# Routed-expert stage: the high half of the normalised tokens moves from a GpSimd copy to ScalarE activations that read the transposed tokens in PSUM

A Trainium2 kernel in raw Bass, reviewed for correctness before it was run.

## The reference

~~~python
import numpy as np
import jax
import jax.numpy as jnp
def _softmax(x, axis=-1):
    return jax.nn.softmax(x, axis=axis)
def _gelu(x):
    return jax.nn.gelu(x, approximate=True)
def _silu(x):
    return jax.nn.silu(x)
def _sigmoid(x):
    return jax.nn.sigmoid(x)
def _layernorm(x, axis=-1, eps=1e-05):
    m = jnp.mean(x, axis=axis, keepdims=True)
    v = jnp.var(x, axis=axis, keepdims=True)
    return (x - m) / jnp.sqrt(v + eps)
def _scatter_add(tgt, idx, src, axis=0):
    return tgt.at[idx].add(src)
def _segment_sum(src, seg, n):
    return jax.ops.segment_sum(src, seg, n)
kernel_name = 'mk_xattn_ffn_d1_seqx_r4_01846d'
def setup_inputs(seed: int=0):
    np.random.seed(seed)
    _w = jnp.asarray
    def _rec_inputs():
        import jax
        import jax.numpy as jnp
        _rk = jax.random.key(seed)
        x = -0.0002928 + 1 * jax.random.normal(jax.random.fold_in(_rk, 1), (8, 512, 256), jnp.float32)
        _lenS = 512 - jax.random.randint(jax.random.fold_in(_rk, 7), (8,), 0, max(1, 512 // 4) + 1, jnp.int32)
        _lenS2 = 512 - jax.random.randint(jax.random.fold_in(_rk, 8), (8,), 0, max(1, 512 // 4) + 1, jnp.int32)
        _ctx_1024P = jax.random.normal(jax.random.fold_in(_rk, 11), (8, 16, 256), jnp.float32)
        _ctx_1024c = jax.random.dirichlet(jax.random.fold_in(_rk, 511), 0.3 * jnp.ones((16,), jnp.float32), (8, 512))
        _ctx_1024t = jnp.einsum('bsk,bkd->bsd', _ctx_1024c, _ctx_1024P)
        _ctx_1024t = _ctx_1024t * jax.lax.rsqrt(jnp.mean(jnp.square(_ctx_1024t)) + 1e-12) * 0.953939
        ctx_1024 = -1.39393e-06 + 0.999914 * (_ctx_1024t + 0.3 * jax.random.normal(jax.random.fold_in(_rk, 611), (8, 512, 256), jnp.float32))
        return (x, ctx_1024)
    x, ctx_1024 = _rec_inputs()
    def _L0_xattn_setup():
        import jax, jax.numpy as jnp
        import numpy as np
        B, S, D, NH = (2, 512, 256, 8)
        DH = D // NH
        EPS = 1e-06
        LN_EPS = 1e-05
        def _mlstm_cell(q, k, v, igate_w, igate_b, fgate_w, fgate_b, ln_scale):
            Slen = q.shape[0]
            ifg = jnp.concatenate([q, k, v], axis=-1)
            ig = (ifg @ igate_w.T + igate_b).T
            fg = (ifg @ fgate_w.T + fgate_b).T
            qh = q.reshape(Slen, NH, DH).transpose(1, 0, 2)
            kh = k.reshape(Slen, NH, DH).transpose(1, 0, 2)
            vh = v.reshape(Slen, NH, DH).transpose(1, 0, 2)
            log_f = jax.nn.log_sigmoid(fg)
            cs = jnp.cumsum(log_f, axis=1)
            fg_mat = cs[:, :, None] - cs[:, None, :]
            mask = jnp.tril(jnp.ones((Slen, Slen), dtype=bool))
            log_fg_mat = jnp.where(mask, fg_mat, -jnp.inf)
            log_D = log_fg_mat + ig[:, None, :]
            max_log_D = jnp.max(log_D, axis=-1, keepdims=True)
            D_mat = jnp.exp(log_D - max_log_D)
            qk = jnp.einsum('hsd,htd->hst', qh, kh) / np.sqrt(DH)
            C = qk * D_mat
            normalizer = jnp.maximum(jnp.abs(C.sum(axis=-1, keepdims=True)), jnp.exp(-max_log_D))
            h = jnp.einsum('hst,htd->hsd', C / (normalizer + EPS), vh)
            h = h.transpose(1, 0, 2).reshape(Slen, D)
            mu = h.mean(axis=-1, keepdims=True)
            var = h.var(axis=-1, keepdims=True)
            return (h - mu) / jnp.sqrt(var + LN_EPS) * ln_scale
        key = jax.random.key(seed)
        ks = jax.random.split(key, 8)
        rnd = lambda k, sh, s=1.0: jax.random.normal(k, sh, dtype=jnp.float32) * s
        return {'q': rnd(ks[0], (B, S, D)), 'k': rnd(ks[1], (B, S, D)), 'v': rnd(ks[2], (B, S, D)), 'igate_w': rnd(ks[3], (NH, 3 * D), 0.02), 'igate_b': jnp.linspace(3.0, 6.0, NH, dtype=jnp.float32), 'fgate_w': rnd(ks[4], (NH, 3 * D), 0.02), 'fgate_b': rnd(ks[5], (NH,), 0.3162278), 'ln_scale': jnp.ones((D,), dtype=jnp.float32)}
    _L0_xattn_all = _L0_xattn_setup()
    _L0_xattn_in = {k: v for k, v in _L0_xattn_all.items() if k in ('igate_w', 'igate_b', 'fgate_w', 'fgate_b', 'ln_scale')}
    del _L0_xattn_all
    def _L0_ffn_setup():
        import jax, jax.numpy as jnp
        import numpy as np
        B, T, C = (2, 256, 256)
        H = 1024
        E_R, E_S, K = (8, 2, 2)
        def _rmsnorm(x, g):
            eps = jnp.finfo(x.dtype).eps
            return x * jax.lax.rsqrt(jnp.mean(x * x, axis=-1, keepdims=True) + eps) * g
        def _experts_mlp(x, g, W1, b1, W2, b2):
            xn = _rmsnorm(x, g)
            h = jnp.einsum('btc,ech->bteh', xn, W1) + b1
            h = jax.nn.gelu(h, approximate=False)
            return jnp.einsum('bteh,ehc->btec', h, W2) + b2
        key = jax.random.key(seed)
        ks = jax.random.split(key, 12)
        s = 0.02
        return {'u': jax.random.normal(ks[0], (B, T, C), dtype=jnp.float32), 'g_shared': jnp.ones((C,), jnp.float32), 'W1_s': jax.random.normal(ks[1], (E_S, C, H), jnp.float32) * s, 'b1_s': jax.random.normal(ks[2], (E_S, H), jnp.float32) * s, 'W2_s': jax.random.normal(ks[3], (E_S, H, C), jnp.float32) * s, 'b2_s': jax.random.normal(ks[4], (E_S, C), jnp.float32) * s, 'g_routed': jnp.ones((C,), jnp.float32), 'W1_r': jax.random.normal(ks[5], (E_R, C, H), jnp.float32) * s, 'b1_r': jax.random.normal(ks[6], (E_R, H), jnp.float32) * s, 'W2_r': jax.random.normal(ks[7], (E_R, H, C), jnp.float32) * s, 'b2_r': jax.random.normal(ks[8], (E_R, C), jnp.float32) * s, 'centroids': jax.random.normal(ks[9], (C, E_R), jnp.float32) * s}
    _L0_ffn_all = _L0_ffn_setup()
    _L0_ffn_in = {k: v for k, v in _L0_ffn_all.items() if k in ('g_shared', 'W1_s', 'b1_s', 'W2_s', 'b2_s', 'g_routed', 'W1_r', 'b1_r', 'W2_r', 'b2_r', 'centroids')}
    del _L0_ffn_all
    return {'x': x, 'ctx_1024': ctx_1024, 'L0_xattn_igate_w': _L0_xattn_in['igate_w'], 'L0_xattn_igate_b': _L0_xattn_in['igate_b'], 'L0_xattn_fgate_w': _L0_xattn_in['fgate_w'], 'L0_xattn_fgate_b': _L0_xattn_in['fgate_b'], 'L0_xattn_ln_scale': _L0_xattn_in['ln_scale'], 'L0_ffn_g_shared': _L0_ffn_in['g_shared'], 'L0_ffn_W1_s': _L0_ffn_in['W1_s'], 'L0_ffn_b1_s': _L0_ffn_in['b1_s'], 'L0_ffn_W2_s': _L0_ffn_in['W2_s'], 'L0_ffn_b2_s': _L0_ffn_in['b2_s'], 'L0_ffn_g_routed': _L0_ffn_in['g_routed'], 'L0_ffn_W1_r': _L0_ffn_in['W1_r'], 'L0_ffn_b1_r': _L0_ffn_in['b1_r'], 'L0_ffn_W2_r': _L0_ffn_in['W2_r'], 'L0_ffn_b2_r': _L0_ffn_in['b2_r'], 'L0_ffn_centroids': _L0_ffn_in['centroids']}
def reference(x, ctx_1024, L0_xattn_igate_w, L0_xattn_igate_b, L0_xattn_fgate_w, L0_xattn_fgate_b, L0_xattn_ln_scale, L0_ffn_g_shared, L0_ffn_W1_s, L0_ffn_b1_s, L0_ffn_W2_s, L0_ffn_b2_s, L0_ffn_g_routed, L0_ffn_W1_r, L0_ffn_b1_r, L0_ffn_W2_r, L0_ffn_b2_r, L0_ffn_centroids):
    import jax
    import jax.numpy as jnp
    def _L0_xattn_ref(q, k, v, igate_w, igate_b, fgate_w, fgate_b, ln_scale):
        import jax, jax.numpy as jnp
        import numpy as np
        B, S, D, NH = (2, 512, 256, 8)
        DH = D // NH
        EPS = 1e-06
        LN_EPS = 1e-05
        def _mlstm_cell(q, k, v, igate_w, igate_b, fgate_w, fgate_b, ln_scale):
            Slen = q.shape[0]
            ifg = jnp.concatenate([q, k, v], axis=-1)
            ig = (ifg @ igate_w.T + igate_b).T
            fg = (ifg @ fgate_w.T + fgate_b).T
            qh = q.reshape(Slen, NH, DH).transpose(1, 0, 2)
            kh = k.reshape(Slen, NH, DH).transpose(1, 0, 2)
            vh = v.reshape(Slen, NH, DH).transpose(1, 0, 2)
            log_f = jax.nn.log_sigmoid(fg)
            cs = jnp.cumsum(log_f, axis=1)
            fg_mat = cs[:, :, None] - cs[:, None, :]
            mask = jnp.tril(jnp.ones((Slen, Slen), dtype=bool))
            log_fg_mat = jnp.where(mask, fg_mat, -jnp.inf)
            log_D = log_fg_mat + ig[:, None, :]
            max_log_D = jnp.max(log_D, axis=-1, keepdims=True)
            D_mat = jnp.exp(log_D - max_log_D)
            qk = jnp.einsum('hsd,htd->hst', qh, kh) / np.sqrt(DH)
            C = qk * D_mat
            normalizer = jnp.maximum(jnp.abs(C.sum(axis=-1, keepdims=True)), jnp.exp(-max_log_D))
            h = jnp.einsum('hst,htd->hsd', C / (normalizer + EPS), vh)
            h = h.transpose(1, 0, 2).reshape(Slen, D)
            mu = h.mean(axis=-1, keepdims=True)
            var = h.var(axis=-1, keepdims=True)
            return (h - mu) / jnp.sqrt(var + LN_EPS) * ln_scale
        return jax.vmap(lambda qq, kk, vv: _mlstm_cell(qq, kk, vv, igate_w, igate_b, fgate_w, fgate_b, ln_scale))(q, k, v)
    def _L0_ffn_ref(u, g_shared, W1_s, b1_s, W2_s, b2_s, g_routed, W1_r, b1_r, W2_r, b2_r, centroids):
        import jax, jax.numpy as jnp
        import numpy as np
        B, T, C = (2, 256, 256)
        H = 1024
        E_R, E_S, K = (8, 2, 2)
        def _rmsnorm(x, g):
            eps = jnp.finfo(x.dtype).eps
            return x * jax.lax.rsqrt(jnp.mean(x * x, axis=-1, keepdims=True) + eps) * g
        def _experts_mlp(x, g, W1, b1, W2, b2):
            xn = _rmsnorm(x, g)
            h = jnp.einsum('btc,ech->bteh', xn, W1) + b1
            h = jax.nn.gelu(h, approximate=False)
            return jnp.einsum('bteh,ehc->btec', h, W2) + b2
        h_s = _experts_mlp(u, g_shared, W1_s, b1_s, W2_s, b2_s).sum(axis=-2)
        scores = jax.nn.sigmoid(u @ centroids)
        gpk, i_topk = jax.lax.top_k(scores, K)
        gk = gpk / scores.sum(axis=-1, keepdims=True)
        routed_all = _experts_mlp(u, g_routed, W1_r, b1_r, W2_r, b2_r)
        routed_topk = jnp.take_along_axis(routed_all, i_topk[..., None], axis=2)
        h_r = (gk[..., None] * routed_topk).sum(axis=-2)
        return u + h_s + h_r
    x = x + _L0_xattn_ref(_layernorm(x, axis=-1), ctx_1024, ctx_1024, L0_xattn_igate_w, L0_xattn_igate_b, L0_xattn_fgate_w, L0_xattn_fgate_b, L0_xattn_ln_scale)
    x = x + _L0_ffn_ref(_layernorm(x, axis=-1), L0_ffn_g_shared, L0_ffn_W1_s, L0_ffn_b1_s, L0_ffn_W2_s, L0_ffn_b2_s, L0_ffn_g_routed, L0_ffn_W1_r, L0_ffn_b1_r, L0_ffn_W2_r, L0_ffn_b2_r, L0_ffn_centroids)
    return x
_drawn_inputs = setup_inputs
def setup_inputs(seed=0):
    import zlib
    import numpy as np
    out = dict(_drawn_inputs(seed))
    spreads = {'L0_xattn_ln_scale': (1.0, 0.2),
     'L0_ffn_g_shared': (1.0, 0.6),
     'L0_ffn_g_routed': (1.0, 0.6)}
    factors = {'L0_ffn_b1_s': 8.0,
     'L0_ffn_b2_s': 5.764,
     'L0_ffn_W1_r': 6.353,
     'L0_ffn_b1_r': 8.0,
     'L0_ffn_W2_r': 6.178,
     'L0_ffn_b2_r': 30.548,
     'L0_ffn_centroids': 7.017}
    for name, (base, spread) in spreads.items():
        noise = np.random.default_rng([zlib.crc32(name.encode()), seed]).standard_normal(out[name].shape)
        drawn = base * np.exp(spread * noise) if base else spread * noise
        out[name] = jnp.asarray(drawn.astype(out[name].dtype))
    for name, factor in factors.items():
        out[name] = (out[name] * factor).astype(out[name].dtype)
    return out
~~~

## The kernel before

This version passed the check below.

Parts that the change does not touch are left out, as marked.

~~~python
import concourse.bass as bass
from concourse import mybir
from contextlib import ExitStack
fp32 = mybir.dt.float32
fp32r = mybir.dt.float32r
bf16 = mybir.dt.bfloat16
i32 = mybir.dt.int32
ALU = mybir.AluOpType
ACT = mybir.ActivationFunctionType
AX = mybir.AxisListType
P = 128
LN_EPS = 1e-5
RMS_EPS = 1.1920928955078125e-07
NORM_EPS = 1e-6
MASKED = -1.0e30
def xattn_moe_kernel(nc, x, ctxt, ig_w, ig_b, fg_w, fg_b, ln_scale, g_s, W1_s, b1_s, W2_s, b2_s,
                     g_r, W1_r, b1_r, W2_r, b2_r, centroids, out):
    B, S, D = x.shape
    NH = ig_w.shape[0]
    DH = D // NH
    J = S // P
    KD = D // P
    HG = NH // KD
    NS, _, HID = W1_s.shape
    NE = W1_r.shape[0]
    M = HID // P
    VW = DH + 1
    HW = HG * VW
    PW = 3 * VW
    VPAD = 2
    C = B * J
    T = 256
    TJ = T // P
    TOPK = 2
    NT = (B * S * TOPK + NE * (T - 1)) // T
    NL = B * S // T
    SCALE = float(DH) ** -0.5
    IG, FG, TR = 0, 32, 64
    NR = 3
    HR = NR * NH
    KE = FG + HR
    CAP = B * S
    XW = D + 4
    RT = CAP // T
    xs_dram = nc.dram_tensor("sorted_tokens", [NE * CAP + T, XW], fp32).ap()
# ... lines 46 to 52 left out
    with whole:
        def sb(stack, name, shape, dt=fp32):
            return stack.enter_context(nc.sbuf_tensor(name, shape, dt))
        def sem(name):
            return whole.enter_context(nc.semaphore(name))
        psum = [whole.enter_context(nc.psum_tensor(f"bank{i}", [P, 512], fp32)) for i in range(8)]
        ident = sb(whole, "ident", [P, P])
        tile_expert = sb(whole, "tile_expert", [P, NT], i32)
        tile_at = sb(whole, "tile_at", [P, NT], i32)
        pad_token = sb(whole, "pad_token", [P, NT, TJ])
        stage_a = ExitStack()
        A = lambda name, shape, dt=fp32: sb(stage_a, name, shape, dt)
# ... lines 65 to 78 left out
        WN = KD * HID
# ... lines 80 to 109 left out
        NPAIR = J * (J - 1) // 2
# ... lines 111 to 126 left out
        NHB = 3
        LAG = 2
# ... lines 129 to 132 left out
        JE = J * NE
# ... lines 134 to 152 left out
        limits = A("limits", [P, RT])
        numbers = A("numbers", [P, NT])
        expert_no = A("expert_no", [P, NE])
        spot = hn[:, :, :, :].rearrange("p j h e -> p (j h e)")
        zeros = base[:, :, :].rearrange("p j d -> p (j d)")[:, 0:XW]
        s_load = sem("s_load")
        LOADS = 3 + 4 * NR + 3 * NS
# ... lines 160 to 164 left out
        with nc.Block() as block:
# ... lines 166 to 189 left out
            @block.gpsimd
            def _(pool):
                nc.gpsimd.memset(ident[:, :], 0.0)
                nc.gpsimd.memset(negsel[:, :], 0.0)
# ... lines 194 to 208 left out
                nc.gpsimd.iota(limits[:, :], pattern=[[T, RT]], base=0, channel_multiplier=0,
                               allow_small_or_imprecise_dtypes=True)
                nc.gpsimd.iota(numbers[:, :], pattern=[[1, NT]], base=0, channel_multiplier=0,
                               allow_small_or_imprecise_dtypes=True)
                nc.gpsimd.iota(expert_no[:, :], pattern=[[1, NE]], base=0, channel_multiplier=0,
# ... lines 214 to 221 left out
                nc.gpsimd.memset(eps[:, 1:2], RMS_EPS).then_inc(s_const, 1)
                pool.wait_ge(s_const, 1)
                nc.gpsimd.affine_select(out=ident[:, :], in_=ident[:, :], compare_op=ALU.not_equal, fill=1.0,
                                        base=0, pattern=[[-1, P]], channel_multiplier=1)
# ... lines 226 to 239 left out
                nc.gpsimd.memset(exp_lhs[0:HR, :], 1.0).then_inc(s_const, 1)
                pool.wait_ge(s_const, 2)
                for r in range(1, NR):
                    nc.gpsimd.affine_select(out=negsel[:, :], in_=negsel[:, :], compare_op=ALU.not_equal, fill=-1.0,
                                            base=-r * NH, pattern=[[-1, NH]], channel_multiplier=1)
                    nc.gpsimd.affine_select(out=pick_row[:, :], in_=pick_row[:, :], compare_op=ALU.not_equal, fill=1.0,
                                            base=-FG - r * NH, pattern=[[-1, NH]], channel_multiplier=1
                                            ).then_inc(s_const, 1)
                    pool.wait_ge(s_const, 2 + r)
                nc.gpsimd.affine_select(out=headmask[:, :], in_=headmask[:, :], compare_op=ALU.is_ge, fill=0.0,
                                        base=DH - 1, pattern=[[DH, HG]], channel_multiplier=-1)
                nc.gpsimd.affine_select(out=blockmask[:, :, :], in_=blockmask[:, :, :], compare_op=ALU.is_ge,
                                        fill=0.0, base=DH - 1, pattern=[[DH, HG], [0, VW]], channel_multiplier=-1)
                nc.gpsimd.tensor_copy(identb[:, :], ident[:, :])
                pool.wait_ge(s_wls, NS)
                nc.gpsimd.memset(spare[:, 0:J * NH * P], 0.0).then_inc(s_const, 1)
                pool.wait_ge(s_const, 5)
                for j in range(J):
                    last = nc.gpsimd.tensor_copy(exp_rhs[FG:KE, j, :, :],
# ... lines 259 to 316 left out
        OWN_FRONT, OWN_BACK, OWN_ROUTE = 25, 51, 21
        U = NS * M
        NW = (J - 1) * (J - 1) * NH
        ORDER = "S 0 H 0 U A 1 U F 1 U Q 2 U F 2 B U P 3 U 3 D U G T E U T U T U R V U V U V U R U W U X C U".split()
# ... lines 321 to 365 left out
        with nc.Block() as block:
# ... lines 367 to 382 left out
            @block.gpsimd
            def _(pool):
                def values(b):
                    pool.wait_ge(s_c, 16 * b + 16)
                    pool.wait_ge(qcT_ready, J * b + J)
                    nc.gpsimd.tensor_copy(vaug[:, :, 0:NH, 0:DH], cb[:, :, :].rearrange("p j (h e) -> p j h e", e=DH)
                                          ).then_inc(vaug_ready, 1)
# ... lines 390 to 393 left out
                def weighted(b):
                    pool.wait_ge(eexp_ready, b + 1)
                    pool.wait_ge(vaug_ready, b + 1)
                    n = 0
                    for j in range(J - 1):
# ... lines 399 to 404 left out
                def scatter(b):
                    pool.wait_ge(slots_ready, b + 1)
                    if b == 0:
                        pool.wait_ge(s_fill, 16)
                    for j in range(J):
                        for k in range(TOPK):
# ... lines 411 to 417 left out
                for b in range(B):
                    scatter(b)
                    if b + 2 < B:
                        values(b + 2)
                        weighted(b + 2)
                pool.wait_ge(s_scat, 16 * TOPK * J * B)
            @block.scalar
            def _(sc):
                def front(b):
# ... lines 427 to 436 left out
                    own.done(nc.scalar.activation(f[:, 0, :], att_bank[3][FG:KE, :], ACT.Abs,
                                                  bias=fg_bias[FG:KE, :]))
                    own.done(nc.scalar.activation(f[:, 1, :], f[:, 0, :], ACT.Exp, scale=-1.0))
                    nc.scalar.activation(f[:, 0, :], f[:, 1, :], ACT.Ln, bias=1.0).then_inc(logsig_ready, 1)
                    own.end()
# ... lines 442 to 478 left out
                def route(b):
                    sc.wait_ge(logit_read, b + 1)
                    nc.scalar.activation(prob[:, :, :], logits[:, :, :], ACT.Exp, scale=-1.0).then_inc(minus_exp, 1)
                    yield
                    yield
# ... lines 484 to 498 left out
            def _(dve):
# ... lines 500 to 735 left out
                def tables():
# ... lines 737 to 748 left out
                    own.done(nc.vector.tensor_tensor_scan(ends, zcol[:, :].to_broadcast([P, NE]), ntile, 0.0, ALU.add, ALU.add))
                    owner = spot[:, 256:256 + NT * NE].rearrange("p (n e) -> p n e", e=NE)
                    begun = spot[:, 640:640 + NT * NE].rearrange("p (n e) -> p n e", e=NE)
                    own_n, past, at = spot[:, 192:192 + NT], spot[:, 64:64 + NT], spot[:, 128:128 + NT]
                    own.done(tt(owner, numbers[:, :].unsqueeze(2).to_broadcast([P, NT, NE]),
                                ends.unsqueeze(1).to_broadcast([P, NT, NE]), ALU.is_ge))
                    nc.vector.tensor_reduce(own_n, owner, AX.X, ALU.add)
                    own.done(tt(begun, owner, ntile.unsqueeze(1).to_broadcast([P, NT, NE]), ALU.mult))
                    own.done(nc.vector.tensor_reduce(past, begun, AX.X, ALU.add))
                    own.done(stt(at, own_n, float(RT), numbers[:, :], ALU.mult, ALU.add))
# ... lines 759 to 761 left out
                    nc.vector.tensor_copy(tile_expert[:, :], own_n)
                    tt(owner, own_n.unsqueeze(2).to_broadcast([P, NT, NE]),
                       expert_no[:, :].unsqueeze(1).to_broadcast([P, NT, NE]), ALU.is_equal)
                    col, diag = spot[0:TJ * NE, 40:41], spot[0:TJ * NE, 48:48 + TJ * NE]
                    dve.wait_ge(absent_turned, 1)
# ... lines 767 to 777 left out
                    for h in range(TJ):
                        own.done(tt(begun, owner, least[:, h:h + 1, :].to_broadcast([P, NT, NE]), ALU.mult))
                        own.done(nc.vector.tensor_reduce(pad_token[:, :, h], begun, AX.X, ALU.add))
                    own.end()
# ... lines 782 to 784 left out
            def _(pe):
                mm, tr = nc.tensor.matmul, nc.tensor.transpose
                def front(b):
# ... lines 788 to 790 left out
                    pe.wait_ge(s_c, 16 * b + 16)
                    if not (isinstance(b, int) and b == 0):
                        pe.wait_ge(hn_ready, J * b)
                    if b > 1:
# ... lines 795 to 815 left out
                def back(b):
                    pe.wait_ge(wv_ready, b + 1)
                    if not (isinstance(b, int) and b == 0):
                        pe.wait_ge(logit_read, b)
                    for g in range(KD):
# ... lines 821 to 828 left out
                    for j in range(J):
                        cj = slice(j * P, (j + 1) * P)
                        if j > 0:
                            pe.wait_ge(hn_ready, J * b + j)
                        if j == 3 and b > 0:
                            pe.wait_ge(counts_read, b)
                        for g in range(KD):
# ... lines 836 to 850 left out
                        if j > 0:
                            for g in range(KD):
                                mm(att_bank[0][:, g * HW:(g + 1) * HW], qcT[:, g, cj], state[:, g, j - 1, :],
                                   start=True, stop=True)
                        pe.wait_ge(ct_ready, J * b + j + 1)
                        vflat = vaug[:, j, :, :].rearrange("p h e -> p (h e)")
                        for h in range(NH):
                            last = mm(att_bank[2 + h // HG][:, (h % HG) * PW:(h % HG + 1) * PW], ct[:, h, :],
                                      vflat[:, h * VW:h * VW + PW], start=True, stop=True)
                        last.then_inc(pv_done, 1)
                        yield
                    for _ in range(6):
                        yield
                    pe.wait_ge(un_ready, b + 1)
                    for k in range(KD):
                        for j in range(J):
                            last = tr(att_bank[k][:, j * P:(j + 1) * P], un[:, j, k * P:(k + 1) * P], ident[:, :])
                    last.then_inc(unT_done, 1)
                    yield
                    pe.wait_ge(unT_ready, b + 1)
                    for j in range(J):
                        for k in range(KD):
                            last = mm(att_bank[2][:, j * NE:(j + 1) * NE], unT[:, k, j * P:(j + 1) * P], cent[:, k, :],
                                      start=k == 0, stop=k == KD - 1)
                    last.then_inc(logit_done, 1)
                    yield
                def second(b, k):
                    pe.wait_ge(hlo_ready, U * b + k + 1)
                    e, m = k // M, k % M
                    wsl = slice(WN + m * D, WN + (m + 1) * D)
                    for j in range(J):
                        for t, (h, w) in enumerate(((hhi, whs), (hhi, wls), (hlo, whs))):
                            last = mm(down_bank[j // 2][:, (j % 2) * D:(j % 2 + 1) * D],
                                      h[:, k % NHB, j * P:(j + 1) * P], w[:, e, wsl],
                                      start=k == 0 and t == 0 and j % 2 == 0, stop=k == U - 1 and t == 2,
                                      skip_group_check=True)
                    last.then_inc(unit_done, 1)
                def unit(b, k):
                    if k == 0:
                        pe.wait_ge(xls_ready, b + 1)
                    if k >= 2:
                        pe.wait_ge(gelu_done, U * b + k - 1)
                    e, m = k // M, k % M
                    for c in range(KD):
                        wsl = slice(c * HID + m * P, c * HID + (m + 1) * P)
                        for t, (w, x_) in enumerate(((whs, xhs), (whs, xls), (wls, xhs))):
                            last = mm(up_bank[k % 2][:, :], w[:, e, wsl], x_[:, c, :],
                                      start=c == 0 and t == 0, stop=c == KD - 1 and t == 2)
                    last.then_inc(up_done, 1)
                    if k >= LAG:
                        second(b, k - LAG)
                    if k == U - 1:
                        for late in range(U - LAG, U):
                            second(b, late)
                def route(b):
                    yield
                    yield
                    pe.wait_ge(picked, b + 1)
                    cb1 = att_bank[1]
                    mm(cb1[:, 0:JE], tri[:, :], sel[:, :], start=True, stop=False, skip_group_check=True)
                    for j in range(1, J):
                        mm(cb1[:, j * NE:JE], ones[:, :], sel[:, 0:JE - j * NE], start=False, stop=j == J - 1,
                           skip_group_check=True)
                    for j in range(J):
                        last = mm(cb1[:, JE:JE + NE], ones[:, :], sel[:, j * NE:(j + 1) * NE], start=False,
                                  stop=j == J - 1, skip_group_check=True)
                    last.then_inc(counted, 1)
                    yield
                    pe.wait_ge(counts_read, b + 1)
                    for j in range(J):
                        last = tr(cb1[0:NE, j * P:(j + 1) * P], gate8[:, j * NE:(j + 1) * NE], ident[:, :])
                    last.then_inc(gT_done, 1)
                    yield
                    pe.wait_ge(gT_ready, b + 1)
                    pe.wait_ge(s_b2, 32)
                    for j in range(J):
                        mm(down_bank[j // 2][:, (j % 2) * D:(j % 2 + 1) * D], gT[:, j * P:(j + 1) * P], b2aug,
                           start=False, stop=False, skip_group_check=True)
                    if b == B - 1:
                        pe.wait_ge(absent_ready, 1)
                        tr(cb1[0:TJ * NE, 0:P], spot[:, 0:TJ * NE], ident[:, :]).then_inc(absent_turned, 1)
                        pe.wait_ge(absent_least, 1)
                        mm(cb1[:, P:P + TJ * NE], ones8[:, :], spot[0:TJ * NE, 48:48 + TJ * NE], start=True, stop=True
                           ).then_inc(absent_spread, 1)
                    yield
                passes(pe, {"front": front, "back": back, "unit": unit, "hand_over": lambda b: None,
                            "base": lambda b: None, "finish": lambda b: None, "route": route})
        stage_a.close()
        stage_c = ExitStack()
        NHB = 8
        LAG = 4
        Cc = lambda name, shape, dt=fp32: sb(stage_c, name, shape, dt)
        PIECE = 2 * WN // M
        NP1 = WN // PIECE
        gr_col = Cc("gr_col", [P, KD])
        raw = [Cc(f"raw_{i}", [P, 2 * WN]) for i in range(2)]
        whi = [Cc(f"whi_{i}", [P, 2 * WN], fp32r) for i in range(2)]
        wlo = [Cc(f"wlo_{i}", [P, 2 * WN], fp32r) for i in range(2)]
        b1 = [Cc(f"b1_{i}", [P, M]) for i in range(2)]
        xt = [Cc(f"xt_{i}", [P, TJ, XW]) for i in range(2)]
        NG = 4
        gate = [Cc(f"gate_{i}", [P, TJ]) for i in range(NG)]
        token = [Cc(f"token_{i}", [P, TJ], i32) for i in range(NG)]
        tokf = Cc("tokf", [P, TJ])
        padf = Cc("padf", [P, TJ])
        xT = Cc("xT", [P, KD, T])
        xhi = [Cc(f"xhi_{i}", [P, KD, T], fp32r) for i in range(2)]
        xlo = [Cc(f"xlo_{i}", [P, KD, T], fp32r) for i in range(2)]
        hraw = Cc("hraw", [P, NHB, T])
        hhi = Cc("hhi", [P, NHB, T], fp32r)
        hlo = Cc("hlo", [P, NHB, T], fp32r)
        yt = [Cc(f"yt_{i}", [P, TJ, D]) for i in range(2)]
        s_gr = sem("s_gr")
        t_x = [sem(f"t_x{i}") for i in range(2)]
        t_w1 = [sem(f"t_w1{i}") for i in range(2)]
        t_w2 = [sem(f"t_w2{i}") for i in range(2)]
        t_b1 = [sem(f"t_b1{i}") for i in range(2)]
        t_whi, t_wpool, t_wlo = sem("t_whi"), sem("t_wpool"), sem("t_wlo")
        t_tr, t_xraw, t_xhi, t_xlo = sem("t_tr"), sem("t_xraw"), sem("t_xhi"), sem("t_xlo")
        t_up, t_gelu, t_hhi, t_hlo, t_step = (sem(n) for n in ("t_up", "t_gelu", "t_hhi", "t_hlo", "t_step"))
        t_y = sem("t_y")
        t_meta, t_own, t_acc = sem("t_meta"), sem("t_own"), sem("t_acc")
        w1_v = W1_r.rearrange("e (k p) h -> e p k h", p=P)
        w2_v = W2_r.rearrange("e (m p) d -> e p m d", p=P)
        b1_v = b1_r.rearrange("e (m p) -> e p m", p=P)
        YB = TJ * D // 512
        NU = 4 // YB
        y_bank = [psum[NU + i * YB:NU + (i + 1) * YB] for i in range(2)]
        x_bank = psum[6:8]
        BY_POOL = (3, 7)
        def piece_of(m):
            return (m - LAG) % M, m >= LAG
        XSTEP = 3
        with nc.Block() as block:
            @block.sync
            def _(sp):
                with nc.allow_non_contiguous_dma(reason="a column per half"):
                    sp.dma_start(gr_col[:, :], g_r.rearrange("(k p) -> p k", p=P)).then_inc(s_gr, 16)
                def body(n, i, r):
                    e = sp.value_load(tile_expert[0:1, n:n + 1], min_val=0, max_val=NE - 1)
                    at = sp.value_load(tile_at[0:1, n:n + 1], min_val=0, max_val=NE * RT)
                    if n > 1:
                        sp.wait_ge(t_wlo, M * (n - 1))
                        sp.wait_ge(t_tr, n - 1)
                        sp.wait_ge(t_meta, n - 1)
                    sp.dma_start(xt[i][:, :, :], xs_v[bass.ds(at, 1)].rearrange("n p j d -> (n p) j d")).then_inc(t_x[i], 16)
                    sp.dma_start(raw[i][:, 0:WN].rearrange("p (k h) -> p k h", k=KD),
                                 w1_v[bass.ds(e, 1)].rearrange("e p k h -> (e p) k h")).then_inc(t_w1[i], 16)
                    sp.dma_start(raw[i][:, WN:2 * WN].rearrange("p (m d) -> p m d", m=M),
                                 w2_v[bass.ds(e, 1)].rearrange("e p m d -> (e p) m d")).then_inc(t_w2[i], 16)
                    if n > 1:
                        sp.wait_ge(t_gelu, M * (n - 1))
                    with nc.allow_non_contiguous_dma(reason="a bias column per hidden chunk"):
                        sp.dma_start(b1[i][:, :], b1_v[bass.ds(e, 1)].rearrange("e p m -> (e p) m")).then_inc(t_b1[i], 16)
                for n in range(NT):
                    body(n, n % 2, n // 2)
            @block.tensor
            def _(pe):
                def transposes(n, i, r):
                    pe.wait_ge(t_x[i], 16 * r + 16)
                    if n > 0:
                        pe.wait_ge(t_xraw, n)
                    for k in range(KD):
                        for j in range(TJ):
                            last = nc.tensor.transpose(x_bank[k][:, j * P:(j + 1) * P], xt[i][:, j, 2 + k * P:2 + (k + 1) * P],
                                                       ident[:, :])
                    last.then_inc(t_tr, 1)
                def second(n, i, m):
                    if m % 2 == 0:
                        pe.wait_ge(t_hhi, (M * n + m) // 2 + 1)
                        pe.wait_ge(t_hlo, (M * n + m) // 2 + 1)
                        pe.wait_ge(t_wlo, M * n + NP1 + m // 2 + 1)
                    if m == 0 and n > 1:
                        pe.wait_ge(t_y, n - 1)
                    h = m % NHB
                    wsl = slice(WN + m * D, WN + (m + 1) * D)
                    for j in range(TJ):
                        for t, (l, w) in enumerate(((hhi, whi), (hhi, wlo), (hlo, whi))):
                            last = nc.tensor.matmul(
                                y_bank[i][j * D // 512][:, (j * D) % 512:(j * D) % 512 + D], l[:, h, j * P:(j + 1) * P],
                                w[i][:, wsl], start=m == 0 and t == 0 and (j * D) % 512 == 0,
                                stop=m == M - 1 and t == 2, skip_group_check=True)
                    last.then_inc(t_step, 1)
                def body(n, i, r):
                    if n == 0:
                        transposes(0, 0, 0)
                    pe.wait_ge(t_xhi, n + 1)
                    pe.wait_ge(t_xlo, n + 1)
                    pe.wait_ge(t_wlo, M * n + NP1)
                    for m in range(M):
                        if not (n == 0 and m < NU):
                            pe.wait_ge(t_gelu, M * n + m - NU + 1)
                        ub = psum[m % NU]
                        for k in range(KD):
                            wsl = slice(k * HID + m * P, k * HID + (m + 1) * P)
                            for t, (w, x_) in enumerate(((whi, xhi), (whi, xlo), (wlo, xhi))):
                                last = nc.tensor.matmul(ub[:, 0:T], w[i][:, wsl], x_[i][:, k, :],
                                                        start=k == 0 and t == 0, stop=k == KD - 1 and t == 2)
                        last.then_inc(t_up, 1)
                        if m == XSTEP and n < NT - 1:
                            transposes(n + 1, 1 - i, r + i)
                        if m >= LAG:
                            second(n, i, m - LAG)
                        elif n > 0:
                            second(n - 1, 1 - i, M - LAG + m)
                    if n == NT - 1:
                        for m in range(M - LAG, M):
                            second(n, i, m)
                for n in range(NT):
                    body(n, n % 2, n // 2)
            @block.scalar
            def _(sc):
                def weights(n, i, r, m):
                    if m == 0:
                        sc.wait_ge(t_w1[i], 16 * r + 16)
                    if m == NP1:
                        sc.wait_ge(t_w2[i], 16 * r + 16)
                    if n > 1 and m == 0:
                        sc.wait_ge(t_step, M * (n - 1))
                    if m in BY_POOL:
                        return
                    psl = slice(m * PIECE, (m + 1) * PIECE)
                    nc.scalar.copy(whi[i][:, psl], raw[i][:, psl]).then_inc(t_whi, 1)
                def output(n, i, r):
                    sc.wait_ge(t_step, M * n + M)
                    sc.wait_ge(t_meta, n + 1)
                    if n > 1:
                        sc.wait_ge(t_acc, 16 * TJ * (n - 1))
                    for j in range(TJ):
                        last = nc.scalar.activation(yt[i][:, j, :], y_bank[i][j * D // 512][:, (j * D) % 512:(j * D) % 512 + D],
                                                    ACT.Copy, scale=gate[n % NG][:, j:j + 1])
                    last.then_inc(t_y, 1)
                def body(n, i, r):
                    if n == 0:
                        for m in range(M - LAG):
                            weights(0, 0, 0, m)
                    sc.wait_ge(t_b1[i], 16 * r + 16)
                    for m in range(M):
                        sc.wait_ge(t_up, M * n + m + 1)
                        if not (n == 0 and m < NHB):
                            sc.wait_ge(t_step, M * n + m - NHB + 1)
                        nc.scalar.activation(hraw[:, m % NHB, :], psum[m % NU][:, 0:T], ACT.Gelu,
                                             bias=b1[i][:, m:m + 1]).then_inc(t_gelu, 1)
                        if m % 2:
                            h = m % NHB
                            sc.wait_ge(t_gelu, M * n + m + 1)
                            nc.scalar.copy(hhi[:, h - 1:h + 1, :], hraw[:, h - 1:h + 1, :]).then_inc(t_hhi, 1)
                        if m == LAG and n > 0:
                            output(n - 1, 1 - i, r - 1 + i)
                        piece, ahead = piece_of(m)
                        if not ahead:
                            weights(n, i, r, piece)
                        elif n < NT - 1:
                            weights(n + 1, 1 - i, r + i, piece)
                    if n == NT - 1:
                        output(n, i, r)
                for n in range(NT):
                    body(n, n % 2, n // 2)
            @block.vector
            def _(dve):
                dve.wait_ge(s_gr, 16)
                def weights(n, i, m):
                    if m in BY_POOL:
                        dve.wait_ge(t_wpool, len(BY_POOL) * n + BY_POOL.index(m) + 1)
                    else:
                        dve.wait_ge(t_whi, (M - len(BY_POOL)) * n + m + 1 - sum(q < m for q in BY_POOL))
                    psl = slice(m * PIECE, (m + 1) * PIECE)
                    nc.vector.tensor_tensor(wlo[i][:, psl], raw[i][:, psl], whi[i][:, psl].bitcast(fp32),
                                            ALU.subtract).then_inc(t_wlo, 1)
                def tokens(n, i):
                    dve.wait_ge(t_tr, n + 1)
                    if n > 0:
                        dve.wait_ge(t_xlo, n)
                    for k in range(KD):
                        last = nc.vector.tensor_scalar(xT[:, k, :], x_bank[k][:, 0:T], gr_col[:, k:k + 1], None, ALU.mult)
                    last.then_inc(t_xraw, 1)
                def tokens_low(n, i):
                    dve.wait_ge(t_xhi, n + 1)
                    nc.vector.tensor_tensor(xlo[i][:, :, :], xT[:, :, :], xhi[i][:, :, :].bitcast(fp32),
                                            ALU.subtract).then_inc(t_xlo, 1)
                def owners(n, i):
                    dve.wait_ge(t_tr, n + 1)
                    if n >= NG:
                        dve.wait_ge(t_acc, 16 * TJ * (n - NG + 1))
                    x_, f = xt[i], XW - 1
                    nc.vector.tensor_tensor(gate[n % NG][:, :].unsqueeze(2), x_[:, :, 0:1], x_[:, :, f:f + 1], ALU.add)
                    nc.vector.tensor_tensor(tokf[:, :].unsqueeze(2), x_[:, :, 1:2], x_[:, :, f - 1:f], ALU.add).then_inc(t_own, 1)
                    dve.wait_ge(t_own, 2 * n + 1)
                    nc.vector.scalar_tensor_tensor(padf[:, :], tokf[:, :], 0.0, pad_token[:, n, :],
                                                   ALU.is_equal, ALU.mult).then_inc(t_own, 1)
                    dve.wait_ge(t_own, 2 * n + 2)
                    nc.vector.scalar_tensor_tensor(token[n % NG][:, :], tokf[:, :], -1.0, padf[:, :], ALU.add, ALU.add
                                                   ).then_inc(t_meta, 1)
                def body(n, i, r):
                    if n == 0:
                        tokens(0, 0)
                        tokens_low(0, 0)
                        for m in range(M - LAG):
                            weights(0, 0, m)
                        owners(0, 0)
                    for m in range(M):
                        if m % 2:
                            h = m % NHB
                            dve.wait_ge(t_hhi, (M * n + m) // 2 + 1)
                            nc.vector.tensor_tensor(hlo[:, h - 1:h + 1, :], hraw[:, h - 1:h + 1, :],
                                                    hhi[:, h - 1:h + 1, :].bitcast(fp32), ALU.subtract).then_inc(t_hlo, 1)
                        piece, ahead = piece_of(m)
                        if not ahead:
                            weights(n, i, piece)
                        elif n < NT - 1:
                            weights(n + 1, 1 - i, piece)
                        if n < NT - 1:
                            if m == XSTEP:
                                tokens(n + 1, 1 - i)
                            if m == M - 2:
                                tokens_low(n + 1, 1 - i)
                            if m == M - 1:
                                owners(n + 1, 1 - i)
                for n in range(NT):
                    body(n, n % 2, n // 2)
            @block.gpsimd
            def _(pool):
                def weights(n, i, r, m):
                    pool.wait_ge(t_w1[i] if m < NP1 else t_w2[i], 16 * r + 16)
                    if n > 1:
                        pool.wait_ge(t_step, M * (n - 1))
                    psl = slice(m * PIECE, (m + 1) * PIECE)
                    nc.gpsimd.tensor_copy(whi[i][:, psl], raw[i][:, psl]).then_inc(t_wpool, 1)
                def tokens(n, i):
                    if n > 1:
                        pool.wait_ge(t_up, M * (n - 1))
                    pool.wait_ge(t_xraw, n + 1)
                    nc.gpsimd.tensor_copy(xhi[i][:, :, :], xT[:, :, :]).then_inc(t_xhi, 1)
                def add_up(n, i):
                    pool.wait_ge(t_y, n + 1)
                    pool.wait_ge(t_meta, n + 1)
                    if n > 0:
                        pool.wait_ge(t_acc, 16 * TJ * n)
                    for j in range(TJ):
                        nc.gpsimd.indirect_dma_start(
                            out=out_r, out_offset=bass.IndirectOffsetOnAxis(ap=token[n % NG][:, j:j + 1], axis=0),
                            in_=yt[i][:, j, :], in_offset=None, compute_op=ALU.add).then_inc(t_acc, 16)
                def body(n, i, r):
                    if n == 0:
                        tokens(0, 0)
                        weights(0, 0, 0, BY_POOL[0])
                        weights(0, 0, 0, BY_POOL[1])
                    if n < NT - 1:
                        tokens(n + 1, 1 - i)
                        weights(n + 1, 1 - i, r + i, BY_POOL[0])
                    if n > 0:
                        add_up(n - 1, 1 - i)
                    if n < NT - 1:
                        weights(n + 1, 1 - i, r + i, BY_POOL[1])
                    else:
                        add_up(n, i)
                for n in range(NT):
                    body(n, n % 2, n // 2)
                pool.wait_ge(t_acc, 16 * TJ * NT)
        stage_c.close()
_INS = ['x', 'ctx_1024', 'L0_xattn_igate_w', 'L0_xattn_igate_b', 'L0_xattn_fgate_w', 'L0_xattn_fgate_b',
        'L0_xattn_ln_scale', 'L0_ffn_g_shared', 'L0_ffn_W1_s', 'L0_ffn_b1_s', 'L0_ffn_W2_s', 'L0_ffn_b2_s',
        'L0_ffn_g_routed', 'L0_ffn_W1_r', 'L0_ffn_b1_r', 'L0_ffn_W2_r', 'L0_ffn_b2_r', 'L0_ffn_centroids']
def kernel(**inputs):
    import numpy as _np
    import concourse.bacc as _bacc
    from concourse import mybir as _mybir
    from concourse.bass_utils import run_bass_kernel_spmd as _run
    nc = _bacc.Bacc("TRN2", target_bir_lowering=False, num_devices=1)
    arrays, args = {}, []
    for name in _INS:
        a = _np.ascontiguousarray(inputs[name])
        arrays[f"in_{name}_dram"] = a
        args.append(nc.dram_tensor(f"in_{name}_dram", a.shape, _mybir.dt.from_np(a.dtype), kind="ExternalInput").ap())
    o = nc.dram_tensor("out_0_dram", inputs['x'].shape, _mybir.dt.float32, kind="ExternalOutput").ap()
    xattn_moe_kernel(nc, *args, o)
    r = _run(nc, [arrays], core_ids=[0])
    return r.results[0]["out_0_dram"]
~~~

## The change

The change takes the token split off GpSimd, which shares SBUF ports with VectorE and also issues the scatter-add DMAs. ScalarE now forms `xhi` directly from `x_bank` with one scaled Copy per 128-column chunk, using `gr_col` as the per-partition scale, so it no longer waits for VectorE to finish `xT`. VectorE still builds `xT` and subtracts `xhi` to obtain `xlo`. The tensor engine gains a wait so that it does not overwrite the transposed tokens before ScalarE has read them.

~~~diff
--- before.py
+++ after.py
@@ -1009,8 +1009,9 @@
                 def transposes(n, i, r):
                     pe.wait_ge(t_x[i], 16 * r + 16)
                     if n > 0:
                         pe.wait_ge(t_xraw, n)
+                        pe.wait_ge(t_xhi, n)
                     for k in range(KD):
                         for j in range(TJ):
                             last = nc.tensor.transpose(x_bank[k][:, j * P:(j + 1) * P], xt[i][:, j, 2 + k * P:2 + (k + 1) * P],
                                                        ident[:, :])
@@ -1070,8 +1071,15 @@
                     if m in BY_POOL:
                         return
                     psl = slice(m * PIECE, (m + 1) * PIECE)
                     nc.scalar.copy(whi[i][:, psl], raw[i][:, psl]).then_inc(t_whi, 1)
+                def tokens(n, i):
+                    if n == 0:
+                        sc.wait_ge(s_gr, 16)
+                    sc.wait_ge(t_tr, n + 1)
+                    for k in range(KD):
+                        last = nc.scalar.activation(xhi[i][:, k, :], x_bank[k][:, 0:T], ACT.Copy, scale=gr_col[:, k:k + 1])
+                    last.then_inc(t_xhi, 1)
                 def output(n, i, r):
                     sc.wait_ge(t_step, M * n + M)
                     sc.wait_ge(t_meta, n + 1)
                     if n > 1:
@@ -1081,8 +1089,9 @@
                                                     ACT.Copy, scale=gate[n % NG][:, j:j + 1])
                     last.then_inc(t_y, 1)
                 def body(n, i, r):
                     if n == 0:
+                        tokens(0, 0)
                         for m in range(M - LAG):
                             weights(0, 0, 0, m)
                     sc.wait_ge(t_b1[i], 16 * r + 16)
                     for m in range(M):
@@ -1094,8 +1103,10 @@
                         if m % 2:
                             h = m % NHB
                             sc.wait_ge(t_gelu, M * n + m + 1)
                             nc.scalar.copy(hhi[:, h - 1:h + 1, :], hraw[:, h - 1:h + 1, :]).then_inc(t_hhi, 1)
+                        if m == XSTEP and n < NT - 1:
+                            tokens(n + 1, 1 - i)
                         if m == LAG and n > 0:
                             output(n - 1, 1 - i, r - 1 + i)
                         piece, ahead = piece_of(m)
                         if not ahead:
@@ -1175,13 +1186,8 @@
                     if n > 1:
                         pool.wait_ge(t_step, M * (n - 1))
                     psl = slice(m * PIECE, (m + 1) * PIECE)
                     nc.gpsimd.tensor_copy(whi[i][:, psl], raw[i][:, psl]).then_inc(t_wpool, 1)
-                def tokens(n, i):
-                    if n > 1:
-                        pool.wait_ge(t_up, M * (n - 1))
-                    pool.wait_ge(t_xraw, n + 1)
-                    nc.gpsimd.tensor_copy(xhi[i][:, :, :], xT[:, :, :]).then_inc(t_xhi, 1)
                 def add_up(n, i):
                     pool.wait_ge(t_y, n + 1)
                     pool.wait_ge(t_meta, n + 1)
                     if n > 0:
@@ -1191,13 +1197,11 @@
                             out=out_r, out_offset=bass.IndirectOffsetOnAxis(ap=token[n % NG][:, j:j + 1], axis=0),
                             in_=yt[i][:, j, :], in_offset=None, compute_op=ALU.add).then_inc(t_acc, 16)
                 def body(n, i, r):
                     if n == 0:
-                        tokens(0, 0)
                         weights(0, 0, 0, BY_POOL[0])
                         weights(0, 0, 0, BY_POOL[1])
                     if n < NT - 1:
-                        tokens(n + 1, 1 - i)
                         weights(n + 1, 1 - i, r + i, BY_POOL[0])
                     if n > 0:
                         add_up(n - 1, 1 - i)
                     if n < NT - 1:
~~~

## The check

The check is the build for the chip, then a run in the instruction-level simulator with its race detector on. The run must end, and the outputs must be finite and agree with the reference within bounds. The ways it can end:

A. it passes
B. a data race: two accesses to the same memory (SBUF, PSUM or DRAM) that nothing orders, a PSUM bank conflict among them
C. a semaphore race: a wait that different increments can meet, or an increment or clear that is not ordered with a wait and can change what the wait sees
D. deadlock or hang: instructions wait on each other for ever, whether the build finds the cycle, the simulator stops, or the run times out
E. NaN or inf turns up in an output or on the way
F. wrong values: finite, but they differ from the reference by more than the check allows
G. a read of memory that was never written or still holds another tile's data, or an access out of bounds
H. the build refuses the kernel: no space, an operand or instruction that the hardware rules do not allow, or a check of the builder such as low-precision accumulation
I. the chip stops the program with an error

## The review, before the run

Sizes: M = 8, KD = 2, TJ = 2, LAG = 4, NU = 4, XSTEP = 3, NP1 = 4, NT = 39. The up banks are psum[0:4], `y_bank` is psum[4] and psum[5], and `x_bank` is psum[6:8].

**`xT`, written and read by VectorE.** This place deserves the least trust.
- `tokens` writes `xT` with two `tensor_scalar` ops and raises `t_xraw`. `tokens_low` reads `xT` after only `dve.wait_ge(t_xhi, n + 1)`.
- Before, `t_xhi` came from GpSimd behind `pool.wait_ge(t_xraw, n + 1)`. VectorE's wait on `t_xhi` therefore also proved that its own writes of `xT` had landed.
- Now ScalarE raises `t_xhi` after `sc.wait_ge(t_tr, n + 1)` alone, and `t_xraw` is not in that chain. The only remaining waiter on `t_xraw` is PE, in the next tile's `transposes`.
- For tile 0 the two functions run back to back. `t_xhi` = 1 follows from `s_gr` and `t_tr` = 1, so nothing orders the `xT` write before the read.
- Later tiles put `tokens(n+1)` at m = 3 and `tokens_low(n+1)` at m = 6. The waits between are `t_hhi` ≥ 4n+3 at m = 5 and some `t_whi` counts.
- Behind them PE has needed at most `t_wlo` ≥ 8n+5. VectorE reaches 8n+8 before `tokens(n+1)`, so no path comes back from the write.
- The Trainium skill page "VectorE: DVE Perf Modes" says the pipeline drain does not make a same-engine read-after-write safe. The kernel follows that rule elsewhere: `dve.wait_ge(t_own, 2 * n + 1)`, `sc.wait_ge(t_gelu, M * n + m + 1)` and the `own.done` chains.

**`x_bank`, psum[6] and psum[7].**
- PE writes it. VectorE and ScalarE both read it, each released by the same `t_tr` ≥ n+1, in the same k order and over all partitions. Nothing orders the two readers.
- The skill page "PSUM — Partial Sum Buffer" reports that ScalarE and VectorE reads of one bank and quadrant collide even when both are reads. This is a second hazard if the detector checks bank conflicts between readers.
- PE against both readers is safe through `t_xraw` ≥ n and the added `pe.wait_ge(t_xhi, n)`.

**`xhi` reuse.** `tokens(n+1)` writes `xhi[1-i]`, last read by tile n-1's up matmuls, which are finished at `t_up` = 8n. ScalarE has already waited for `t_up` ≥ 8n+4 at m = 3. Safe.

**`xlo` reuse.** VectorE's `t_xhi` wait carries that same `t_up` wait. Safe.

**`xT` reuse.** `dve.wait_ge(t_xlo, n)` precedes each rewrite, and GpSimd no longer reads `xT`. Safe.

**Counts.** `t_xhi` rises once per tile, 39 times, only from ScalarE. PE and VectorE wait for n+1, and `transposes` waits for n. No mixed incrementers.

**Deadlock.** ScalarE at m = 3 needs `t_tr` = n+2. PE issues those transposes right after up chunk 3, and they need `t_xraw` = n+1, `t_xhi` = n+1 and the `xt` load. The load needs `t_wlo` ≥ 8n, `t_tr` ≥ n and `t_meta` ≥ n for n ≥ 1, all reached earlier. Tile 0 needs only `s_gr` and the first load. No cycle.

**GpSimd.** `weights` keeps its `t_step` and DMA waits, and `add_up` keeps its waits on `t_y`, `t_meta` and `t_acc`. Removing `tokens` loses no guard there.

**Operands and initialisation.** ScalarE already runs Copy with a [P, 1] scale in `output` and already writes fp32r through `nc.scalar.copy`. `gr_col` is guarded by `s_gr` on ScalarE. Both chunks of `xhi` are written in full.

**Numerics.** Both engines form the same fp32 product. `xlo` subtracts the rounded `xhi`, so the split still sums to `xT`.

The suspicion about `xT` is not closed by any line, and the shared bank read is a second open one. Both are unordered accesses.

Chances: A 11%, B 82%, C 1%, D 1%, E 1%, F 1%, G 1%, H 1%, I 1%.

Forecast: B

## The result

The version failed with a data race.

~~~text
PsumBankConflict: PSUM bank conflict (core 0): Activation READ(bank6) and the earlier DVE READ(bank6) both use PSUM bank 6, partitions 0-31, and nothing orders them: the earlier instruction is DVE instruction #1611 and engine Activation is only synchronized with DVE instructions through #1610. Two engines may not access one 2048-byte PSUM bank within the same 32-partition quadrant at the same time, reads included and whether or not their bytes overlap (here partitions 0-127 on DVE and 0-127 on Activation): the bank is one single-ported RAM per partition and the hardware does not arbitrate. On trn2 the NEFF runs to completion and NRT reports TRAINIUM_NC_ERROR_TYPE_PSUM_COLLISION (NRT_EXEC_COMPLETED_WITH_ERR, code 1004), a colliding read can return corrupted data and a colliding Activation or DVE write is mostly dropped; measured for every pairing of a PE write, an Activation read or write and a DVE read or write in one block, clean across quadrants and across banks. Order the two with a semaphore wait, or put them on different banks. (neuron-cc's scheduler fences such pairs, in a pass concourse does not run; Tile serializes the accesses to each PSUM bank.)
Prior Instruction I-16578 : DVE TensorScalarPtr wait:S[t_tr]>=1 out=[dt.float32@xT_set:[[512, 128], [1, 256]]] in=[dt.float32@bank6_set:[[512, 128], [1, 256]], dt.float32@gr_col_set:[[2, 128], [1, 1]]] op0=AluOpType.mult reverse0=False op1=AluOpType.bypass reverse1=False apply_transpose=False is_tensor_scalar_addr=False is_scalar_tensor_tensor=False is_tensor_tensor_scan=False negate_second_output=False 
Current Instruction I-14637 : ACT Activation wait:S[t_tr]>=1 out=[dt.float32r@xhi_0_set:[[512, 128], [1, 256]]] in=[dt.float32@bank6_set:[[512, 128], [1, 256]], 0, dt.float32@gr_col_set:[[2, 128], [1, 1]], 0] func=ActivationFunctionType.Copy 
~~~

## The repair

A later version passed the same check. Against the failing version:

~~~diff
--- before.py
+++ after.py
@@ -1004,19 +1004,18 @@
                         sp.dma_start(b1[i][:, :], b1_v[bass.ds(e, 1)].rearrange("e p m -> (e p) m")).then_inc(t_b1[i], 16)
                 for n in range(NT):
                     body(n, n % 2, n // 2)
             @block.tensor
             def _(pe):
                 def transposes(n, i, r):
                     pe.wait_ge(t_x[i], 16 * r + 16)
                     if n > 0:
                         pe.wait_ge(t_xraw, n)
-                        pe.wait_ge(t_xhi, n)
                     for k in range(KD):
                         for j in range(TJ):
                             last = nc.tensor.transpose(x_bank[k][:, j * P:(j + 1) * P], xt[i][:, j, 2 + k * P:2 + (k + 1) * P],
                                                        ident[:, :])
                     last.then_inc(t_tr, 1)
                 def second(n, i, m):
                     if m % 2 == 0:
                         pe.wait_ge(t_hhi, (M * n + m) // 2 + 1)
                         pe.wait_ge(t_hlo, (M * n + m) // 2 + 1)
@@ -1067,24 +1066,20 @@
                     if m == NP1:
                         sc.wait_ge(t_w2[i], 16 * r + 16)
                     if n > 1 and m == 0:
                         sc.wait_ge(t_step, M * (n - 1))
                     if m in BY_POOL:
                         return
                     psl = slice(m * PIECE, (m + 1) * PIECE)
                     nc.scalar.copy(whi[i][:, psl], raw[i][:, psl]).then_inc(t_whi, 1)
                 def tokens(n, i):
-                    if n == 0:
-                        sc.wait_ge(s_gr, 16)
-                    sc.wait_ge(t_tr, n + 1)
-                    for k in range(KD):
-                        last = nc.scalar.activation(xhi[i][:, k, :], x_bank[k][:, 0:T], ACT.Copy, scale=gr_col[:, k:k + 1])
-                    last.then_inc(t_xhi, 1)
+                    sc.wait_ge(t_xraw, n + 1)
+                    nc.scalar.copy(xhi[i][:, :, :], xT[:, :, :]).then_inc(t_xhi, 1)
                 def output(n, i, r):
                     sc.wait_ge(t_step, M * n + M)
                     sc.wait_ge(t_meta, n + 1)
                     if n > 1:
                         sc.wait_ge(t_acc, 16 * TJ * (n - 1))
                     for j in range(TJ):
                         last = nc.scalar.activation(yt[i][:, j, :], y_bank[i][j * D // 512][:, (j * D) % 512:(j * D) % 512 + D],
                                                     ACT.Copy, scale=gate[n % NG][:, j:j + 1])
                     last.then_inc(t_y, 1)
@@ -1098,19 +1093,19 @@
                         sc.wait_ge(t_up, M * n + m + 1)
                         if not (n == 0 and m < NHB):
                             sc.wait_ge(t_step, M * n + m - NHB + 1)
                         nc.scalar.activation(hraw[:, m % NHB, :], psum[m % NU][:, 0:T], ACT.Gelu,
                                              bias=b1[i][:, m:m + 1]).then_inc(t_gelu, 1)
                         if m % 2:
                             h = m % NHB
                             sc.wait_ge(t_gelu, M * n + m + 1)
                             nc.scalar.copy(hhi[:, h - 1:h + 1, :], hraw[:, h - 1:h + 1, :]).then_inc(t_hhi, 1)
-                        if m == XSTEP and n < NT - 1:
+                        if m == LAG and n < NT - 1:
                             tokens(n + 1, 1 - i)
                         if m == LAG and n > 0:
                             output(n - 1, 1 - i, r - 1 + i)
                         piece, ahead = piece_of(m)
                         if not ahead:
                             weights(n, i, r, piece)
                         elif n < NT - 1:
                             weights(n + 1, 1 - i, r + i, piece)
                     if n == NT - 1:
~~~

## Which parts matter

Each of these was run through the same check:

- only the part of the repair at lines 1013 to 1013 (from `pe.wait_ge(t_xhi, n)`) of the failing version: failed with a data race, as before
- only the part of the repair at lines 1076 to 1081 (from `if n == 0:`) of the failing version: passed the check
- only the part of the repair at lines 1107 to 1107 (from `if m == XSTEP and n < NT - 1:`) of the failing version: failed with a data race, as before

## Why

**The fault.** Two engines read the transposed tokens in PSUM with nothing between them. VectorE's `tokens` has `dve.wait_ge(t_tr, n + 1)` and then reads `x_bank[k][:, 0:T]` into `xT`. The new ScalarE `tokens` has `sc.wait_ge(t_tr, n + 1)` and then reads the same `x_bank[k][:, 0:T]` into `xhi[i]`. One increment of `t_tr` releases both, and neither waits for the other.

**How the message arises.** `x_bank = psum[6:8]`, so k = 0 is bank 6. Both printed instructions wait for `S[t_tr]>=1`, and n + 1 = 1 gives n = 0. The Activation writes `xhi_0`, which is i = 0. The pair is therefore the k = 0 read of tile 0 on each engine, over partitions 0-127. The detector found ScalarE synchronised with VectorE only through #1610, while the VectorE read is #1611. Both accesses are reads; the rule counts them because a PSUM bank is a single-ported RAM per partition.

In the version before, VectorE was the only reader of `x_bank`. GpSimd copied `xT` out of SBUF behind `pool.wait_ge(t_xraw, n + 1)`.

**What the added PE wait does.** `pe.wait_ge(t_xhi, n)` keeps PE from overwriting the banks before ScalarE has read them. It orders PE against ScalarE, as the wait on `t_xraw` orders PE against VectorE, and says nothing about one reader against the other.

**The repair.** The runs of parts isolate it. Replacing the body of ScalarE's `tokens` alone passes:
- `sc.wait_ge(t_xraw, n + 1)` followed by `nc.scalar.copy(xhi[i][:, :, :], xT[:, :, :])` takes ScalarE off banks 6 and 7. VectorE is again their only reader.
- ScalarE reads `xT` only after VectorE's last `tensor_scalar` has raised `t_xraw`.
- The next rewrite of `xT` is held by `dve.wait_ge(t_xlo, n)`, and `t_xlo` follows `t_xhi`, so the new reader is covered too.

This is a cure. It removes the conflicting access and puts a semaphore on the new one.

The same part restores a second chain. `t_xhi` now implies `t_xraw`, so `dve.wait_ge(t_xhi, n + 1)` in `tokens_low` again proves that VectorE's own writes of `xT` have landed. The failing version had lost that.

**The other two parts.** Each fails alone as before. Deleting `pe.wait_ge(t_xhi, n)` is a clean-up: once ScalarE no longer reads `x_bank`, `pe.wait_ge(t_xraw, n)` covers the only reader. Moving `tokens(n + 1, 1 - i)` from `XSTEP` to `LAG` makes ScalarE ask for the tokens one chunk later; the part that passed alone kept `XSTEP`, so the check does not need the move.

**A smaller change, not run.** Keep ScalarE reading `x_bank`, but wait for `t_xraw` at `n + 1` instead of `t_tr`. That would put its bank read after VectorE's and restore the `xT` chain.

**Not settled.** The only failure printed in full is the bank conflict. No run shows whether the detector would also have refused the unproved `xT` write-then-read on VectorE, because the passing repair closes both at once.

## On a chip

Yes, it would do harm when the two reads overlap, which can happen since one semaphore count releases both: the Trainium skill page on PSUM measured ScalarE and VectorE reads of one bank and quadrant raising `PSUM_COLLISION` (status 1004), with 65 to 83 % of a whole-bank read wrong when both start together, and less for smaller footprints such as the 256 of 512 columns read here. The lost ordering on `xT` is a hazard by the skill's VectorE page, which says the drain does not make a same-engine read-after-write safe, but no run shown exercised it.

## The review in hindsight

The forecast was right. The step that matches the tool is the `x_bank` item: both readers "released by the same `t_tr` ≥ n+1, in the same k order and over all partitions. Nothing orders the two readers."

The order of the two suspicions did not match the report. The review called `xT` the place that "deserves the least trust" and made the bank read "a second hazard if the detector checks bank conflicts between readers". That condition was not needed: the check names a PSUM bank conflict among its data races, and the page the review cited counts reads against reads as collisions.

The code also shows which pair a run meets first. `tokens_low` reads `xT` only after `t_xhi`, and ScalarE raises `t_xhi` only once its reads of `x_bank` are done. The bank reads therefore come before the doubtful `xT` read in every tile.

The `xT` suspicion remains a sound reading of the lost `t_xraw` link, but no run shown tests it on its own. The safe items (counts, deadlock, reuse of `xhi`, `xlo` and `xT`) are contradicted by nothing in the message or the partial runs.

## What to carry to other kernels

When work moves to an engine that reads PSUM, list every other engine that reads the same bank and quadrant, not only the one that writes it. Two readers on different engines released by the same semaphore count are not ordered by it, and in one PSUM bank and quadrant two reads at the same time collide just as a read and a write do; a wait added on the writing engine does not separate them. When the producer of a semaphore changes, also check what its waiters used to learn through the old producer's own waits.
